# A change to a kernel

A Trainium2 kernel in Tile for eight cores. Each change is traced through the code before it is run; then its result is given, and at the end why.

## The inputs

From the reference program:

~~~python
kernel_name = 'mk_macaron_d1_jaxref_r8_251d3d'
~~~

The reference program's inputs, by name, type and shape, before any split over the cores:

~~~text
L0_attn_x: bfloat16 [4, 1024, 128]
L0_attn_w_attn: bfloat16 [384, 128]
L0_attn_b_attn: bfloat16 [384]
L0_attn_la_attn: bfloat16 [32, 128]
L0_attn_lb_attn: bfloat16 [384, 32]
L0_attn_w_proj: bfloat16 [128, 128]
L0_attn_b_proj: bfloat16 [128]
L0_attn_la_proj: bfloat16 [32, 128]
L0_attn_lb_proj: bfloat16 [128, 32]
L0_ffn_wg_red: bfloat16 [16, 128]
L0_ffn_wg: bfloat16 [8, 16]
L0_ffn_w1: bfloat16 [8, 128, 512]
L0_ffn_b1: bfloat16 [8, 512]
L0_ffn_w2: bfloat16 [8, 512, 128]
L0_ffn_b2: bfloat16 [8, 128]
~~~

## The kernel

This version passes the check below.

~~~python
import numpy as np
from concourse import mybir, bass
import concourse.replica_groups as rg
from concourse.libnrt import PhysicalAddress
BF = mybir.dt.bfloat16
F32 = mybir.dt.float32
I32 = mybir.dt.int32
AF = mybir.ActivationFunctionType
OP = mybir.AluOpType
AX = mybir.AxisListType
POOL = mybir.EngineType.Pool
PE = mybir.EngineType.PE
ACT = mybir.EngineType.Activation
NE = 8
SC = 1.0 / np.sqrt(8.0)
def input_shard_spec():
    return {"L0_attn_x": (("core_a", "core_b"), None, None)}
def _route(arm, rank):
    base = arm.logical - arm.logical % 8
    ph = rg.logical_to_physical_core_id(base + rank, arm.node_id_4)
    pa = PhysicalAddress.from_phys(ph, node_id=arm.node_id_4)
    return dict(pid=pa.pnc, routing_id=pa.rid, dma_engine_mask=rg.get_dma_mask_from_physical(int(arm) % 128, ph))
def kernel(tc, ins, outs):
    nc = tc.nc
    I = {k.replace("L0_", ""): v for k, v in ins.items()}
    with (
        tc.sbuf_pool(name="cst", bufs=1) as cst,
        tc.sbuf_pool(name="wk", bufs=2) as wk,
        tc.sbuf_pool(name="pp", bufs=10) as pp,
        tc.psum_pool(name="psS", bufs=2) as psS,
        tc.psum_pool(name="psY", bufs=2) as psY,
        tc.psum_pool(name="psM", bufs=2) as psM,
    ):
        def mf32(nm):
            return psM.tile([128, 512], F32, name=nm, tag="M")
        def mbf(nm):
            return psM.tile([128, 1024], BF, name=nm, tag="M")
        identf = cst.tile([128, 128], F32, name="identf")
        nc.gpsimd.memset(identf[:], 1.0)
        nc.gpsimd.affine_select(out=identf[:], in_=identf[:], pattern=[[1, 128]], base=0, channel_multiplier=-1, compare_op=OP.is_equal, fill=0.0)
        Tb = cst.tile([128, 128], BF, name="Tb")
        nc.gpsimd.affine_select(out=Tb[:], in_=identf[:], pattern=[[0, 128]], base=-127, channel_multiplier=1, compare_op=OP.not_equal, fill=-1.0)
        zz = cst.tile([128, 512], BF, name="zz")
        nc.vector.memset(zz[:], 0.0)
        pid = nc.sync.partition_id()
        par = nc.sync.snap(pid % 2)
        xb = cst.tile([128, 4, 128], BF, name="xb")
        xv = I["attn_x"][0].rearrange("(t i two) c -> i t two c", two=2, i=128)
        w1s = cst.tile([128, NE, 512], BF, name="w1s")
        w1p = cst.tile([128, NE, 512], BF, name="w1p")
        w2s = cst.tile([128, NE, 4, 128], BF, name="w2s")
        wgr = cst.tile([16, 128], BF, name="wgr")
        wgs = cst.tile([NE, 16], BF, name="wgs")
        b2s = cst.tile([NE, 128], BF, name="b2s")
        for e in range(0, NE, 2):
            nc.scalar.dma_start(out=w1s[:, e:e + 2], in_=I["ffn_w1"][e:e + 2].rearrange("e c h -> c e h"))
        nc.sync.dma_start(out=xb[:, 0:2], in_=xv[:, 0:2, bass.ds(par, 1), :])
        nc.sync.dma_start(out=wgr[:], in_=I["ffn_wg_red"][:, :])
        nc.sync.dma_start(out=wgs[:], in_=I["ffn_wg"][:, :])
        nc.sync.dma_start(out=xb[:, 2:4], in_=xv[:, 2:4, bass.ds(par, 1), :])
        for e in range(0, NE, 2):
            nc.sync.dma_start(out=w2s[:, e:e + 2], in_=I["ffn_w2"][e:e + 2].rearrange("e (p j) c -> p e (j c)", p=128).rearrange("p e (j c) -> p e j c", c=128))
        nc.gpsimd.dma_start(out=w1p[127:128], in_=I["ffn_b1"][:, :].unsqueeze(0))
        misc = np.zeros((128, 4 + 16 + 2), np.float32)
        for j in range(4):
            misc[:, j] = (np.arange(128) // 8) % 4 == j
        misc[:, 4:20] = np.tile(np.arange(8, 0, -1), 2)[None, :]
        misc[:, 20:22] = 1.0
        misc[1, 20] = 0.0
        misc_d = nc.inline_tensor(misc, "c_misc")
        misc = cst.tile([128, 20], F32, name="misc")
        nc.gpsimd.dma_start(out=misc[:], in_=misc_d[:, 0:20])
        nc.gpsimd.dma_start(out=b2s[:], in_=I["ffn_b2"][:, :])
        wat = cst.tile([128, 3, 128], BF, name="wat")
        nc.gpsimd.dma_start(out=wat[:], in_=I["attn_w_attn"].rearrange("(a p) c -> p a c", p=128))
        lbt = cst.tile([128, 3, 32], BF, name="lbt")
        nc.gpsimd.dma_start(out=lbt[:], in_=I["attn_lb_attn"].rearrange("(a p) c -> p a c", p=128))
        la = cst.tile([32, 128], BF, name="la")
        nc.gpsimd.dma_start(out=la[:], in_=I["attn_la_attn"][:, :])
        wpt = cst.tile([128, 128], BF, name="wpt")
        nc.sync.dma_start(out=wpt[:], in_=I["attn_w_proj"][:, :])
        lbp = cst.tile([128, 32], BF, name="lbp")
        nc.sync.dma_start(out=lbp[:], in_=I["attn_lb_proj"][:, :])
        lap = cst.tile([32, 128], BF, name="lap")
        nc.sync.dma_start(out=lap[:], in_=I["attn_la_proj"][:, :])
        bat = cst.tile([1, 384], BF, name="bat")
        nc.sync.dma_start(out=bat[:], in_=I["attn_b_attn"][:].unsqueeze(0))
        bpr = cst.tile([1, 128], BF, name="bpr")
        nc.sync.dma_start(out=bpr[:], in_=I["attn_b_proj"][:].unsqueeze(0))
        v0 = cst.tile([128, 1], F32, name="v0")
        nc.sync.dma_start(out=v0[:], in_=misc_d[:, 20:22][:, bass.ds(par, 1)])
        ident = cst.tile([128, 128], BF, name="ident")
        nc.vector.tensor_copy(ident[:], identf[:])
        onesb = cst.tile([1, 128], BF, name="onesb")
        nc.vector.memset(onesb[:], 1.0)
        meanf = cst.tile([128, 128], F32, name="meanf")
        nc.vector.memset(meanf[:], 1.0 / 128)
        xnf = []
        for a in range(4):
            t_ = cst.tile([128, 2, 128], BF, name=f"xnf{a}")
            nc.vector.memset(t_[:, :, 127:128], 1.0)
            xnf.append(t_)
        rev = misc[:, 4:20].rearrange("p (t e) -> p t e", t=2)
        vs = cst.tile([128, 8, 16, 9], BF, name="vs")
        nc.gpsimd.memset(vs[:], 1.0)
        xpeer = cst.tile([128, 520], BF, name="xpeer")
        nc.gpsimd.memset(xpeer[:], 0)
        gath = cst.tile([128, 4, 4, 2, 128], BF, name="gath")
        nc.gpsimd.memset(gath[:], 0)
        nc.scalar.preload_act_table(AF.Gelu)
        pz = psM.tile([128, 512], F32, name="pz", tag="M")
        for _ in range(6):
            nc.tensor.matmul(pz[:], lhsT=zz[:, 0:128], rhs=zz[:], start=True, stop=True, skip_group_check=True)
        def w1prep(es):
            n = len(es)
            pu = psS.tile([128, 2, 512], F32, name="puw", tag="S") if n == 2 else psM.tile([128, 1, 512], F32, name="puw1", tag="M")
            for k, e in enumerate(es):
                nc.tensor.matmul(pu[:, k], lhsT=Tb[:], rhs=w1s[:, e], start=True, stop=True, skip_group_check=True)
            if n == 2:
                nc.scalar.activation(w1p[0:127, es[0]:es[0] + 2], pu[0:127], AF.Copy)
            else:
                nc.vector.tensor_copy(w1p[0:127, es[0]], pu[0:127, 0])
        def rsqrt(v, shape, nm):
            yi = wk.tile(shape, I32, name="yi" + nm)
            t = wk.tile(shape, F32, name="nt" + nm)
            nc.vector.tensor_scalar(out=yi[:], in0=v.bitcast(I32), scalar1=1, scalar2=None, op0=OP.logical_shift_right)
            nc.vector.tensor_scalar(out=yi[:], in0=yi[:], scalar1=-1.0, scalar2=float(0x5F1FFFF9), op0=OP.mult, op1=OP.add)
            y = yi[:].bitcast(F32)
            K = 0.703952253
            for a0, a1 in ((-1.0, 2.38924456), (-0.5 * K ** 3, 1.5 * K)):
                nc.vector.tensor_mul(t[:], y, y)
                nc.vector.scalar_tensor_tensor(out=t[:], in0=t[:], scalar=a0, in1=v, op0=OP.mult, op1=OP.mult)
                nc.vector.scalar_tensor_tensor(out=y, in0=t[:], scalar=a1, in1=y, op0=OP.add, op1=OP.mult)
            return y
        wc = cst.tile([128, 8], F32, name="wc")
        def gate_w():
            wgf = cst.tile([NE, 16], F32, name="wgf")
            nc.vector.tensor_copy(wgf[:], wgs[:])
            wsq = cst.tile([NE, 16], F32, name="wsq")
            nc.vector.tensor_mul(wsq[:], wgf[:], wgf[:])
            wss = cst.tile([NE, 1], F32, name="wss")
            nc.vector.tensor_reduce(out=wss[:], in_=wsq[:], axis=AX.X, op=OP.add)
            nc.vector.tensor_scalar_max(wss[:], wss[:], 1e-8)
            wrs = rsqrt(wss[:], [NE, 1], "wg")
            nc.vector.tensor_scalar_mul(wgf[:], wgf[:], wrs)
            yield
            psw = mf32("psw")
            nc.tensor.transpose(psw[0:16, 0:8], wgf[:], identf[0:8, 0:8])
            yield
            wgT = cst.tile([16, 8], F32, name="wgT")
            nc.vector.tensor_copy(wgT[:], psw[0:16, 0:8])
            wgrf = cst.tile([16, 128], F32, name="wgrf")
            nc.vector.tensor_copy(wgrf[:], wgr[:])
            nc.tensor.matmul(psw[:, 8:16], lhsT=wgrf[:], rhs=wgT[:], start=True, stop=True)
            wc0 = cst.tile([128, 8], F32, name="wc0")
            nc.vector.tensor_copy(wc0[:], psw[:, 8:16])
            yield
            nc.tensor.matmul(psw[:, 16:24], lhsT=meanf[:], rhs=wc0[:], start=True, stop=True)
            nc.vector.tensor_sub(wc[:], wc0[:], psw[:, 16:24])
        def ln(xf, h, nm, dst, ncol, res, gap=0):
            st = wk.tile([128, 2, 6], F32, name="st" + nm)
            mv = wk.tile([128, 2, 2], F32, name="mv" + nm)
            for k in range(2):
                nc.vector.bn_stats(out=st[:, k], in_=xf[:, 2 * h + k])
                nc.vector.bn_aggr(out=mv[:, k], in_=st[:, k])
            ve = wk.tile([128, 2], F32, name="ve" + nm)
            nc.vector.tensor_scalar_add(ve[:], mv[:, :, 1], 1e-5)
            y = rsqrt(ve[:], [128, 2], nm)
            for k in range(2):
                nc.vector.tensor_scalar(out=dst[:, k, 0:ncol], in0=xf[:, 2 * h + k, 0:ncol], scalar1=mv[:, k, 0:1], scalar2=y[:, k:k + 1], op0=OP.subtract, op1=OP.mult)
            res["rs"] = y
            for _ in range(gap):
                yield
            ptr = mbf("ptr")
            for k in range(2):
                nc.tensor.transpose(ptr[:, 128 * k:128 * k + 128], dst[:, k], ident[:])
            xnT = wk.tile([128, 256], BF, name="xnT" + nm)
            nc.vector.tensor_copy(xnT[:], ptr[:, 0:256])
            res["xnT"] = xnT
        def gating(xf, h, nm, bf, res):
            pt = mbf("ptx") if bf else mf32("ptx")
            for k in range(2):
                nc.tensor.transpose(pt[:, 128 * k:128 * k + 128], xf[:, 2 * h + k], (ident if bf else identf)[:])
            xT = wk.tile([128, 256], F32, name="xT" + nm)
            nc.vector.tensor_copy(xT[:], pt[:, 0:256])
            yield
            plg = mf32("plg")
            for k in range(2):
                nc.tensor.matmul(plg[:, 8 * k:8 * k + 8], lhsT=xT[:, 128 * k:128 * k + 128], rhs=wc[:], start=True, stop=True, skip_group_check=True)
            lg = wk.tile([128, 2, NE], F32, name="lg" + nm)
            nc.vector.tensor_copy(lg[:], plg[:, 0:16].rearrange("p (t e) -> p t e", t=2))
            mx = wk.tile([128, 2], F32, name="mx" + nm)
            nc.vector.tensor_reduce(out=mx[:], in_=lg[:], axis=AX.X, op=OP.max)
            d = wk.tile([128, 2, NE], F32, name="d" + nm)
            nc.vector.tensor_sub(d[:], lg[:], mx[:].unsqueeze(2).to_broadcast([128, 2, NE]))
            ds = wk.tile([128, 2, NE], F32, name="ds" + nm)
            nc.vector.tensor_mul(ds[:], d[:], res["rs"].unsqueeze(2).to_broadcast([128, 2, NE]))
            eq = wk.tile([128, 2, NE], F32, name="eq" + nm)
            nc.vector.scalar_tensor_tensor(out=eq[:], in0=d[:], scalar=0.0, in1=rev, op0=OP.is_equal, op1=OP.mult)
            m2 = wk.tile([128, 2], F32, name="m2" + nm)
            nc.vector.tensor_reduce(out=m2[:], in_=eq[:], axis=AX.X, op=OP.max)
            oh = wk.tile([128, 2, NE], BF, name="oh" + nm)
            nc.vector.tensor_tensor(out=oh[:], in0=eq[:], in1=m2[:].unsqueeze(2).to_broadcast([128, 2, NE]), op=OP.is_equal)
            yield
            th = wk.tile([128, 2, NE], F32, name="th" + nm)
            nc.scalar.activation(th[:], ds[:], AF.Tanh, scale=0.5)
            pot = mbf("pot")
            for k in range(2):
                nc.tensor.transpose(pot[0:8, 128 * k:128 * k + 128], oh[:, k], ident[:])
            ohT = wk.tile([8, 256], BF, name="ohT" + nm)
            nc.vector.tensor_copy(ohT[:], pot[0:8, 0:256])
            den = wk.tile([128, 2, NE], F32, name="den" + nm)
            nc.vector.tensor_scalar(out=den[:], in0=th[:], scalar1=-1.0, scalar2=1.0, op0=OP.mult, op1=OP.add)
            nc.vector.reciprocal(den[:], den[:])
            nc.vector.scalar_tensor_tensor(out=th[:], in0=th[:], scalar=1.0, in1=den[:], op0=OP.add, op1=OP.mult)
            sm = wk.tile([128, 2], F32, name="sm" + nm)
            nc.vector.tensor_reduce(out=sm[:], in_=th[:], axis=AX.X, op=OP.add)
            nc.vector.tensor_scalar_mul(sm[:], sm[:], 2.0)
            nc.vector.reciprocal(sm[:], sm[:])
            fac = wk.tile([128, 2, NE], F32, name="fac" + nm)
            nc.vector.tensor_mul(fac[:], oh[:], sm[:].unsqueeze(2).to_broadcast([128, 2, NE]))
            yield
            pb = mf32("pb")
            acc = wk.tile([128, 2, 128], F32, name="acc" + nm)
            for k in range(2):
                nc.tensor.matmul(pb[:, 128 * k:128 * k + 128], lhsT=ohT[:, 128 * k:128 * k + 128], rhs=b2s[:], start=True, stop=True, skip_group_check=True)
            for k in range(2):
                nc.vector.scalar_tensor_tensor(out=acc[:, k], in0=pb[:, 128 * k:128 * k + 128], scalar=sm[:, k:k + 1], in1=xf[:, 2 * h + k], op0=OP.mult, op1=OP.add)
            res["acc"] = acc
            res["fac"] = fac
        def ffn_main(res, xo_of, hook):
            hhs = {}
            def up(e):
                pu = psS.tile([128, 2, 512], F32, name="pu", tag="S")
                for jj in range(4):
                    nc.tensor.matmul(pu[:, jj // 2, 256 * (jj % 2):256 * (jj % 2) + 256], lhsT=w1p[:, e].rearrange("c (p j) -> c j p", j=4)[:, jj], rhs=res["xnT"][:], start=True, stop=True, skip_group_check=True)
                hh = wk.tile([128, 4, 256], BF, name="hh", tag="hh", bufs=4)
                nc.scalar.activation(hh[:], pu[:].rearrange("p a (b c) -> p (a b) c", b=2), AF.Gelu)
                hhs[e] = hh
            up(0)
            pend = []
            for e in range(NE):
                if e + 1 < NE:
                    up(e + 1)
                hh = hhs[e]
                if e % 2 == 0:
                    po = psY.tile([128, 2, 2, 128], F32, name="po", tag="Y")
                for k in range(2):
                    for jj in range(4):
                        nc.tensor.matmul(po[:, e % 2, k], lhsT=hh[:, jj, 128 * k:128 * k + 128], rhs=w2s[:, e, jj], start=(jj == 0), stop=(jj == 3), skip_group_check=True)
                    pend.append((e, k, po))
                hook(e)
                if "fac" in res:
                    for e_, k, po_ in pend:
                        fac, acc = res["fac"], res["acc"]
                        nc.vector.scalar_tensor_tensor(out=acc[:, k] if e_ < NE - 1 else xo_of(k), in0=po_[:, e_ % 2, k], scalar=fac[:, k, e_:e_ + 1], in1=acc[:, k], op0=OP.mult, op1=OP.add)
                    pend = []
        def fold(wsrc, n, lbsrc, lasrc, dst):
            ptr = psM.tile([128, 2, 512], BF, name="ptrw", tag="M")
            for a in range(n):
                nc.tensor.transpose(ptr[:, 0, 128 * a:128 * a + 128], wsrc[:, a], ident[:])
                nc.tensor.transpose(ptr[0:32, 1, 128 * a:128 * a + 128], lbsrc[:, a], ident[:])
            lbT = wk.tile([32, 384], BF, name="lbT")
            nc.vector.tensor_scalar_mul(lbT[:, 0:128 * n], ptr[0:32, 1, 0:128 * n], 0.5)
            wT = wk.tile([128, 384], BF, name="wT")
            nc.vector.tensor_copy(wT[:, 0:128 * n], ptr[:, 0, 0:128 * n])
            yield
            pf = mf32("pf")
            nc.tensor.matmul(pf[:, 0:128 * n], lhsT=lasrc[:], rhs=lbT[:, 0:128 * n], start=True, stop=True)
            nc.vector.tensor_add(dst, pf[:, 0:128 * n], wT[:, 0:128 * n])
        AT = cst.tile([128, 384], BF, name="AT")
        PT = cst.tile([128, 128], BF, name="PT")
        bqc = cst.tile([128, 2], F32, name="bqc")
        bbc = cst.tile([128, 2, 128], F32, name="bbc")
        def attn_prep():
            yield from fold(wat, 3, lbt, la, AT[:])
            yield
            yield from fold(wpt[:].unsqueeze(1), 1, lbp[:].unsqueeze(1), lap, PT[:])
            yield
            pbq = mf32("pbq")
            for a, s in enumerate((0, 256)):
                nc.tensor.matmul(pbq[:, a:a + 1], lhsT=bat[:, s:s + 128], rhs=onesb[:, 0:1], start=True, stop=True, skip_group_check=True)
            nc.vector.tensor_copy(bqc[:], pbq[:, 0:2])
            bvc = cst.tile([128, 1], BF, name="bvc")
            nc.vector.tensor_copy(bvc[:], bqc[:, 1:2])
            yield
            nc.tensor.matmul(pbq[0:1, 128:256], lhsT=bvc[:], rhs=PT[:], start=True, stop=True, skip_group_check=True)
            pbv = cst.tile([1, 128], BF, name="pbv")
            nc.vector.tensor_copy(pbv[:], pbq[0:1, 128:256])
            yield
            nc.tensor.matmul(pbq[:, 256:384], lhsT=onesb[:], rhs=bpr[:], start=True, stop=False, skip_group_check=True)
            nc.tensor.matmul(pbq[:, 256:384], lhsT=onesb[:], rhs=pbv[:], start=False, stop=True, skip_group_check=True)
            for k in range(2):
                nc.vector.tensor_copy(bbc[:, k], pbq[:, 256:384])
        x1 = cst.tile([128, 4, 128], F32, name="x1")
        x1b = cst.tile([128, 4, 128], F32, name="x1b")
        x2 = cst.tile([128, 4, 128], F32, name="x2")
        xall = cst.tile([128, 8, 64, 2], BF, name="xall")
        qm = [cst.tile([128, 4, 256], BF, name=f"qm{h}") for h in range(2)]
        kT = [cst.tile([128, 4, 128], BF, name=f"kT{h}") for h in range(2)]
        def run(g):
            for _ in g:
                pass
        class Q:
            def __init__(self, *g):
                self.g = list(g)
            def step(self, n=1):
                for _ in range(n):
                    while self.g:
                        try:
                            next(self.g[0])
                            break
                        except StopIteration:
                            self.g.pop(0)
            def drain(self):
                while self.g:
                    self.step()
        def wait(n):
            for _ in range(n):
                yield
        with tc.manual_schedule(engines={PE, ACT}), tc.collective(replica_groups=[list(range(8))], shared_outs=[xpeer[:], gath[:]], sems=4) as cc:
            def lnb(h, gap):
                xn = wk.tile([128, 2, 128], BF, name="xnb")
                res = {}
                yield from ln(x1, h, "b", xn, 128, res, gap)
                xnT = res["xnT"]
                for arm in tc.SwitchCoreId([POOL], n=128):
                    sh = arm.logical % 2
                    cc.remote_dma(xpeer[:, 256 * h + sh:256 * h + sh + 256], xnT[:], remote_sem=cc.sems[h], **_route(arm, (arm.logical % 8) ^ 1))
                cc.wait_inc(cc.sems[h], 16, acquire=[xpeer[:, 256 * h:256 * h + 257]])
                nc.vector.tensor_copy(xall[:, 4 * h:4 * h + 4, :, 0], xnT[:].rearrange("p (m i) -> p m i", m=4))
                yield
                pq = mf32("pq")
                nc.tensor.matmul(pq[:, 0:256], lhsT=AT[:, 0:128], rhs=xnT[:], start=True, stop=True)
                qf = wk.tile([128, 256], BF, name="qf")
                nc.vector.tensor_scalar_add(qf[:], pq[:, 0:256], bqc[:, 0:1])
                for jj in range(4):
                    nc.vector.tensor_scalar_mul(qm[h][:, jj], qf[:], misc[:, jj:jj + 1])
                nc.gpsimd.tensor_add(x1b[:, 2 * h:2 * h + 2], x1[:, 2 * h:2 * h + 2], bbc[:])
                yield
            def kv(h):
                nc.vector.tensor_copy(xall[:, 4 * h:4 * h + 4, :, 1], xpeer[:, 256 * h:256 * h + 256].rearrange("p (m i) -> p m i", m=4))
                pk = mf32("pk")
                nc.tensor.matmul(pk[:], lhsT=AT[:, 128:256], rhs=xall[:, 4 * h:4 * h + 4].rearrange("p m i s -> p (m i s)"), start=True, stop=True)
                nc.vector.tensor_copy(kT[h][:].rearrange("p m i -> p (m i)"), pk[:])
                pv_ = mf32("pv")
                for k in range(4):
                    nc.tensor.matmul(pv_[:, 128 * k:128 * k + 128], lhsT=xall[:, 4 * h + k].rearrange("p i s -> p (i s)"), rhs=AT[:, 256:384], start=True, stop=True, skip_group_check=True)
                nc.vector.tensor_copy(vs[:, 4 * h:4 * h + 4, :, 0:8], pv_[:].rearrange("p (m h d) -> p m h d", m=4, h=16))
                if h == 0:
                    nc.vector.tensor_scalar_mul(vs[:, 0], vs[:, 0], v0[:])
                yield
            def attn(h, hook):
                ya = psY.tile([128, 2, 16, 9], F32, name="ya", tag="Y")
                b0 = 4 * h
                def piece(S, b, off, r, jj, m):
                    q0 = max(0, 64 * (m - b0))
                    n = 256 - q0
                    nc.tensor.matmul(S[:, b, off:off + n], lhsT=kT[m // 4][32 * r:32 * r + 32, m % 4], rhs=qm[h][32 * r:32 * r + 32, jj, q0:256], start=True, stop=True, skip_group_check=True)
                    return off + n
                def causal(ap, n):
                    nc.gpsimd.affine_select(out=ap, in_=ap, pattern=[[0, n], [2, 64]], base=1, channel_multiplier=-1, compare_op=OP.is_ge, fill=0.0)
                loc = {}
                def shared(rp):
                    S = psS.tile([128, 2, 512], F32, name="S", tag="S")
                    P = pp.tile([128, 2, 512], BF, name="Psh", tag="Psh", bufs=2)
                    for jj in range(4):
                        for b, r in enumerate(rp):
                            piece(S, b, 128 * jj, r, jj, b0 + 2)
                            loc[(r, jj, b0 + 2)] = (P, b, 128 * jj)
                    nc.scalar.activation(P[:], S[:], AF.Exp, scale=SC)
                    causal(P[:].rearrange("p b (j i) -> p (b j) i", j=4)[:, :, 0:64], 8)
                def tile_(rp, jj, ms):
                    S = psS.tile([128, 2, 512], F32, name="S", tag="S")
                    P = pp.tile([128, 2, 512], BF, name="P", tag="P")
                    offs = [0, 0]
                    for m in ms:
                        for b, r in enumerate(rp):
                            loc[(r, jj, m)] = (P, b, offs[b])
                            offs[b] = piece(S, b, offs[b], r, jj, m)
                    nc.scalar.activation(P[:], S[:], AF.Exp, scale=SC)
                    if ms[0] == b0:
                        for off in (0, 256, 448):
                            causal(P[:, :, off:off + 64], 2)
                def pv(r, jj, u):
                    hd = 4 * r + jj
                    dst = ya[:, u, hd]
                    ms = list(range(0, b0 + 2 * u + 2))
                    for m in ms:
                        Pt, b, off = loc[(r, jj, m)]
                        q0 = 128 * u - max(0, 64 * (m - b0))
                        if q0 >= 0:
                            nc.tensor.matmul(dst, lhsT=Pt[:, b, off + q0:off + q0 + 128], rhs=vs[:, m, hd], start=(m == 0), stop=(m == ms[-1]), skip_group_check=True)
                        else:
                            nc.tensor.matmul(dst[64:128], lhsT=Pt[:, b, off:off + 64], rhs=vs[:, m, hd], start=False, stop=True, skip_group_check=True)
                steps = []
                pend = []
                for rp in ((0, 1), (2, 3)):
                    steps.append((lambda rp=rp: shared(rp), []))
                    for jj in range(4):
                        tl = ([[0, 1], [2, 3]] if h else []) + [[b0, b0 + 1, b0 + 3]]
                        for n_, ms in enumerate(tl):
                            last = n_ == len(tl) - 1
                            steps.append((lambda rp=rp, jj=jj, ms=ms: tile_(rp, jj, ms), [(r, jj, u) for r in rp for u in range(2)] if last else []))
                LAG = 2
                for n_, (f, pvs) in enumerate(steps):
                    f()
                    pend.append([n_, pvs])
                    if n_ >= LAG:
                        for a_ in pend.pop(0)[1]:
                            pv(*a_)
                    hook(n_)
                for _, pvs in pend:
                    for a_ in pvs:
                        pv(*a_)
                return ya
            def proj(h, ya):
                rec = wk.tile([128, 2, 16], F32, name="rec")
                nc.vector.reciprocal(rec[:], ya[:, :, :, 8])
                yb = wk.tile([128, 2, 128], BF, name="yb")
                nc.vector.tensor_mul(yb[:].rearrange("p u (h d) -> p (u h) d", h=16), ya[:, :, :, 0:8].rearrange("p u h d -> p (u h) d"), rec[:].rearrange("p u h -> p (u h)").unsqueeze(2).to_broadcast([128, 32, 8]))
                yield
                pyt = mbf("pyt")
                for u in range(2):
                    nc.tensor.transpose(pyt[:, 128 * u:128 * u + 128], yb[:, u], ident[:])
                yT = wk.tile([128, 256], BF, name="yT")
                nc.vector.tensor_copy(yT[:], pyt[:, 0:256])
                yield
                pw = mf32("pw")
                for u in range(2):
                    nc.tensor.matmul(pw[:, 128 * u:128 * u + 128], lhsT=yT[:, 128 * u:128 * u + 128], rhs=PT[:], start=True, stop=True, skip_group_check=True)
                nc.vector.tensor_add(x2[:, 2 * h:2 * h + 2].rearrange("p t c -> p (t c)"), pw[:, 0:256], x1b[:, 2 * h:2 * h + 2].rearrange("p t c -> p (t c)"))
            def send(h):
                for arm in tc.SwitchCoreId([POOL], n=128):
                    r = arm.logical % 8
                    if r != 0:
                        for t in (2 * h, 2 * h + 1):
                            cc.remote_dma(gath[:, r // 2, t, r % 2], gath[:, 0, t, 0], remote_sem=cc.sems[2 + h], **_route(arm, 0))
                    else:
                        tot = 0
                        for k in range(1, 8):
                            s = rg.logical_to_physical_core_id(arm.logical + k, arm.node_id_4)
                            tot += 2 * bin(rg.get_dma_mask_from_physical(s, int(arm) % 128)).count("1")
                        cc.wait_inc(cc.sems[2 + h], tot, acquire=[gath[:, :, 2 * h:2 * h + 2]])
                for b in range(4):
                    o = outs[0][b].rearrange("(t i two) c -> i t (two c)", two=2, i=128)[:, 2 * h:2 * h + 2]
                    (nc.sync, nc.scalar)[b % 2].dma_start(out=o, in_=gath[:, b, 2 * h:2 * h + 2].rearrange("p t s c -> p t (s c)"))
            R = [{} for _ in range(4)]
            w1prep([0, 1])
            w1prep([2, 3])
            w1prep([4, 5])
            run(ln(xb, 0, "a0", xnf[0], 127, R[0]))
            w1prep([6])
            w1prep([7])
            q = Q(gate_w(), gating(xb, 0, "a0", True, R[0]), ln(xb, 1, "a1", xnf[1], 127, R[1], 1), gating(xb, 1, "a1", True, R[1]))
            ffn_main(R[0], lambda k: x1[:, k], lambda e: q.step(2 if e < 5 else 1))
            q.drain()
            q = Q(attn_prep(), lnb(0, 1), kv(0))
            ffn_main(R[1], lambda k: x1[:, 2 + k], lambda e: q.step(2 if e < 3 else 1))
            q.drain()
            q = Q(lnb(1, 4), kv(1))
            ya0 = attn(0, lambda n: q.step() if n >= 1 else None)
            q.drain()
            q = Q(proj(0, ya0), ln(x2, 0, "c0", xnf[2], 127, R[2], 3), gating(x2, 0, "c0", False, R[2]))
            ya1 = attn(1, lambda n: q.step() if n >= 2 else None)
            q.drain()
            q = Q(proj(1, ya1), ln(x2, 1, "c1", xnf[3], 127, R[3], 2), gating(x2, 1, "c1", False, R[3]))
            ffn_main(R[2], lambda k: gath[:, 0, k, 0], lambda e: q.step())
            q.drain()
            send(0)
            ffn_main(R[3], lambda k: gath[:, 0, 2 + k, 0], lambda e: None)
            send(1)
~~~

## The check

Each version is built for the chip and then run in the instruction-level simulator with its race detector on. The run must end, and the outputs must be finite and agree with the reference within bounds. A version can fail by a data race, a semaphore race, a deadlock, NaN or inf, wrong values, a read of memory that it has not written, or a refusal by the build. The simulator fills memory that was never written with NaN and refuses most reads of bytes that still belong to an earlier tile. Tile gives a tile its slot at its first write; tiles of one tag take their slots in the order in which the code first writes them, while other ready work may be reordered; a deadlock over slots is found when the kernel is built. The race detector takes semaphore waits and drains, with what follows from them, as order. Queue order serves between TensorE's matmuls and transposes, except in the row-tile case below; on another engine it does not order a compute instruction's write after an earlier compute instruction's read, whatever the distance. It also counts as data races, when nothing orders them, two engines on one PSUM bank and 32-partition quadrant, reads included; two matmuls from different row tiles of one tiling mode into one bank and quadrant; and two Pool instructions in which different Q7 cores both read or both write the same 16 partitions, the cores being counted from each operand's start partition. A wait on an engine's compute instruction covers its earlier compute instructions. Most reads of SBUF or PSUM bytes last written under another tensor's name are refused, padding included.

## Change 1, to the kernel above

~~~diff
--- before.py
+++ after.py
@@ -38,6 +38,8 @@
         identf = cst.tile([128, 128], F32, name="identf")
         nc.gpsimd.memset(identf[:], 1.0)
         nc.gpsimd.affine_select(out=identf[:], in_=identf[:], pattern=[[1, 128]], base=0, channel_multiplier=-1, compare_op=OP.is_equal, fill=0.0)
+        ident = cst.tile([128, 128], BF, name="ident")
+        nc.gpsimd.tensor_copy(ident[:], identf[:])
         Tb = cst.tile([128, 128], BF, name="Tb")
         nc.gpsimd.affine_select(out=Tb[:], in_=identf[:], pattern=[[0, 128]], base=-127, channel_multiplier=1, compare_op=OP.not_equal, fill=-1.0)
         zz = cst.tile([128, 512], BF, name="zz")
@@ -61,15 +63,15 @@
         for e in range(0, NE, 2):
             nc.sync.dma_start(out=w2s[:, e:e + 2], in_=I["ffn_w2"][e:e + 2].rearrange("e (p j) c -> p e (j c)", p=128).rearrange("p e (j c) -> p e j c", c=128))
         nc.gpsimd.dma_start(out=w1p[127:128], in_=I["ffn_b1"][:, :].unsqueeze(0))
-        misc = np.zeros((128, 4 + 16 + 2), np.float32)
+        misc = np.zeros((128, 4 + 32 + 2), np.float32)
         for j in range(4):
             misc[:, j] = (np.arange(128) // 8) % 4 == j
-        misc[:, 4:20] = np.tile(np.arange(8, 0, -1), 2)[None, :]
-        misc[:, 20:22] = 1.0
-        misc[1, 20] = 0.0
+        misc[:, 4:36] = np.tile(np.arange(8, 0, -1), 4)[None, :]
+        misc[:, 36:38] = 1.0
+        misc[1, 36] = 0.0
         misc_d = nc.inline_tensor(misc, "c_misc")
-        misc = cst.tile([128, 20], F32, name="misc")
-        nc.gpsimd.dma_start(out=misc[:], in_=misc_d[:, 0:20])
+        misc = cst.tile([128, 36], F32, name="misc")
+        nc.gpsimd.dma_start(out=misc[:], in_=misc_d[:, 0:36])
         nc.gpsimd.dma_start(out=b2s[:], in_=I["ffn_b2"][:, :])
         wat = cst.tile([128, 3, 128], BF, name="wat")
         nc.gpsimd.dma_start(out=wat[:], in_=I["attn_w_attn"].rearrange("(a p) c -> p a c", p=128))
@@ -88,19 +90,15 @@
         bpr = cst.tile([1, 128], BF, name="bpr")
         nc.sync.dma_start(out=bpr[:], in_=I["attn_b_proj"][:].unsqueeze(0))
         v0 = cst.tile([128, 1], F32, name="v0")
-        nc.sync.dma_start(out=v0[:], in_=misc_d[:, 20:22][:, bass.ds(par, 1)])
-        ident = cst.tile([128, 128], BF, name="ident")
-        nc.vector.tensor_copy(ident[:], identf[:])
+        nc.sync.dma_start(out=v0[:], in_=misc_d[:, 36:38][:, bass.ds(par, 1)])
         onesb = cst.tile([1, 128], BF, name="onesb")
         nc.vector.memset(onesb[:], 1.0)
-        meanf = cst.tile([128, 128], F32, name="meanf")
-        nc.vector.memset(meanf[:], 1.0 / 128)
         xnf = []
         for a in range(4):
             t_ = cst.tile([128, 2, 128], BF, name=f"xnf{a}")
             nc.vector.memset(t_[:, :, 127:128], 1.0)
             xnf.append(t_)
-        rev = misc[:, 4:20].rearrange("p (t e) -> p t e", t=2)
+        rev = misc[:, 4:36].rearrange("p (t e) -> p t e", t=4)
         vs = cst.tile([128, 8, 16, 9], BF, name="vs")
         nc.gpsimd.memset(vs[:], 1.0)
         xpeer = cst.tile([128, 520], BF, name="xpeer")
@@ -120,52 +118,37 @@
                 nc.scalar.activation(w1p[0:127, es[0]:es[0] + 2], pu[0:127], AF.Copy)
             else:
                 nc.vector.tensor_copy(w1p[0:127, es[0]], pu[0:127, 0])
-        def rsqrt(v, shape, nm):
-            yi = wk.tile(shape, I32, name="yi" + nm)
-            t = wk.tile(shape, F32, name="nt" + nm)
-            nc.vector.tensor_scalar(out=yi[:], in0=v.bitcast(I32), scalar1=1, scalar2=None, op0=OP.logical_shift_right)
-            nc.vector.tensor_scalar(out=yi[:], in0=yi[:], scalar1=-1.0, scalar2=float(0x5F1FFFF9), op0=OP.mult, op1=OP.add)
-            y = yi[:].bitcast(F32)
-            K = 0.703952253
-            for a0, a1 in ((-1.0, 2.38924456), (-0.5 * K ** 3, 1.5 * K)):
-                nc.vector.tensor_mul(t[:], y, y)
-                nc.vector.scalar_tensor_tensor(out=t[:], in0=t[:], scalar=a0, in1=v, op0=OP.mult, op1=OP.mult)
-                nc.vector.scalar_tensor_tensor(out=y, in0=t[:], scalar=a1, in1=y, op0=OP.add, op1=OP.mult)
-            return y
         wc = cst.tile([128, 8], F32, name="wc")
         def gate_w():
-            wgf = cst.tile([NE, 16], F32, name="wgf")
-            nc.vector.tensor_copy(wgf[:], wgs[:])
             wsq = cst.tile([NE, 16], F32, name="wsq")
-            nc.vector.tensor_mul(wsq[:], wgf[:], wgf[:])
+            nc.vector.tensor_mul(wsq[:], wgs[:], wgs[:])
             wss = cst.tile([NE, 1], F32, name="wss")
             nc.vector.tensor_reduce(out=wss[:], in_=wsq[:], axis=AX.X, op=OP.add)
-            nc.vector.tensor_scalar_max(wss[:], wss[:], 1e-8)
-            wrs = rsqrt(wss[:], [NE, 1], "wg")
-            nc.vector.tensor_scalar_mul(wgf[:], wgf[:], wrs)
+            nc.gpsimd.tensor_scalar(out=wss[:], in0=wss[:], scalar1=1e-8, scalar2=-0.5, op0=OP.max, op1=OP.pow)
+            wrm = cst.tile([16, 1], F32, name="wrm")
+            nc.vector.tensor_reduce(out=wrm[:], in_=wgr[:], axis=AX.X, op=OP.add)
+            nc.vector.tensor_scalar_mul(wrm[:], wrm[:], 1.0 / 128)
+            wgrf = cst.tile([16, 128], F32, name="wgrf")
+            nc.vector.tensor_scalar(out=wgrf[:], in0=wgr[:], scalar1=wrm[:], scalar2=None, op0=OP.subtract)
+            wgf = cst.tile([NE, 16], F32, name="wgf")
+            nc.vector.tensor_scalar_mul(wgf[:], wgs[:], wss[:])
             yield
             psw = mf32("psw")
             nc.tensor.transpose(psw[0:16, 0:8], wgf[:], identf[0:8, 0:8])
-            yield
             wgT = cst.tile([16, 8], F32, name="wgT")
             nc.vector.tensor_copy(wgT[:], psw[0:16, 0:8])
-            wgrf = cst.tile([16, 128], F32, name="wgrf")
-            nc.vector.tensor_copy(wgrf[:], wgr[:])
+            yield
             nc.tensor.matmul(psw[:, 8:16], lhsT=wgrf[:], rhs=wgT[:], start=True, stop=True)
-            wc0 = cst.tile([128, 8], F32, name="wc0")
-            nc.vector.tensor_copy(wc0[:], psw[:, 8:16])
-            yield
-            nc.tensor.matmul(psw[:, 16:24], lhsT=meanf[:], rhs=wc0[:], start=True, stop=True)
-            nc.vector.tensor_sub(wc[:], wc0[:], psw[:, 16:24])
+            nc.vector.tensor_copy(wc[:], psw[:, 8:16])
         def ln(xf, h, nm, dst, ncol, res, gap=0):
             st = wk.tile([128, 2, 6], F32, name="st" + nm)
             mv = wk.tile([128, 2, 2], F32, name="mv" + nm)
             for k in range(2):
                 nc.vector.bn_stats(out=st[:, k], in_=xf[:, 2 * h + k])
                 nc.vector.bn_aggr(out=mv[:, k], in_=st[:, k])
-            ve = wk.tile([128, 2], F32, name="ve" + nm)
-            nc.vector.tensor_scalar_add(ve[:], mv[:, :, 1], 1e-5)
-            y = rsqrt(ve[:], [128, 2], nm)
+            yt = wk.tile([128, 2], F32, name="rs" + nm)
+            nc.gpsimd.tensor_scalar(out=yt[:], in0=mv[:, :, 1], scalar1=1e-5, scalar2=-0.5, op0=OP.add, op1=OP.pow)
+            y = yt[:]
             for k in range(2):
                 nc.vector.tensor_scalar(out=dst[:, k, 0:ncol], in0=xf[:, 2 * h + k, 0:ncol], scalar1=mv[:, k, 0:1], scalar2=y[:, k:k + 1], op0=OP.subtract, op1=OP.mult)
             res["rs"] = y
@@ -177,57 +160,62 @@
             xnT = wk.tile([128, 256], BF, name="xnT" + nm)
             nc.vector.tensor_copy(xnT[:], ptr[:, 0:256])
             res["xnT"] = xnT
-        def gating(xf, h, nm, bf, res):
-            pt = mbf("ptx") if bf else mf32("ptx")
-            for k in range(2):
-                nc.tensor.transpose(pt[:, 128 * k:128 * k + 128], xf[:, 2 * h + k], (ident if bf else identf)[:])
-            xT = wk.tile([128, 256], F32, name="xT" + nm)
-            nc.vector.tensor_copy(xT[:], pt[:, 0:256])
+        def gating(xf, ts, nm, bf, rss, ress):
+            n = len(ts)
+            xTs = []
+            for a in range(0, n, 2):
+                pt = mbf("ptx") if bf else mf32("ptx")
+                for k in range(2):
+                    nc.tensor.transpose(pt[:, 128 * k:128 * k + 128], xf[:, ts[a + k]], (ident if bf else identf)[:])
+                xT = wk.tile([128, 256], F32, name=f"xT{a}" + nm)
+                nc.vector.tensor_copy(xT[:], pt[:, 0:256])
+                xTs.append(xT)
             yield
             plg = mf32("plg")
-            for k in range(2):
-                nc.tensor.matmul(plg[:, 8 * k:8 * k + 8], lhsT=xT[:, 128 * k:128 * k + 128], rhs=wc[:], start=True, stop=True, skip_group_check=True)
-            lg = wk.tile([128, 2, NE], F32, name="lg" + nm)
-            nc.vector.tensor_copy(lg[:], plg[:, 0:16].rearrange("p (t e) -> p t e", t=2))
-            mx = wk.tile([128, 2], F32, name="mx" + nm)
-            nc.vector.tensor_reduce(out=mx[:], in_=lg[:], axis=AX.X, op=OP.max)
-            d = wk.tile([128, 2, NE], F32, name="d" + nm)
-            nc.vector.tensor_sub(d[:], lg[:], mx[:].unsqueeze(2).to_broadcast([128, 2, NE]))
-            ds = wk.tile([128, 2, NE], F32, name="ds" + nm)
-            nc.vector.tensor_mul(ds[:], d[:], res["rs"].unsqueeze(2).to_broadcast([128, 2, NE]))
-            eq = wk.tile([128, 2, NE], F32, name="eq" + nm)
-            nc.vector.scalar_tensor_tensor(out=eq[:], in0=d[:], scalar=0.0, in1=rev, op0=OP.is_equal, op1=OP.mult)
-            m2 = wk.tile([128, 2], F32, name="m2" + nm)
+            for a in range(n):
+                nc.tensor.matmul(plg[:, 8 * a:8 * a + 8], lhsT=xTs[a // 2][:, 128 * (a % 2):128 * (a % 2) + 128], rhs=wc[:], start=True, stop=True, skip_group_check=True)
+            pl = plg[:, 0:8 * n].rearrange("p (t e) -> p t e", t=n)
+            bc = [128, n, NE]
+            mx = wk.tile([128, n], F32, name="mx" + nm)
+            nc.vector.tensor_reduce(out=mx[:], in_=pl, axis=AX.X, op=OP.max)
+            d = wk.tile(bc, F32, name="d" + nm)
+            nc.vector.tensor_sub(d[:], pl, mx[:].unsqueeze(2).to_broadcast(bc))
+            eq = wk.tile(bc, F32, name="eq" + nm)
+            nc.vector.scalar_tensor_tensor(out=eq[:], in0=d[:], scalar=0.0, in1=rev[:, 0:n], op0=OP.is_equal, op1=OP.mult)
+            ds = wk.tile(bc, F32, name="ds" + nm)
+            for a, rs in enumerate(rss):
+                nc.vector.tensor_mul(ds[:, 2 * a:2 * a + 2], d[:, 2 * a:2 * a + 2], rs.unsqueeze(2).to_broadcast([128, 2, NE]))
+            m2 = wk.tile([128, n], F32, name="m2" + nm)
             nc.vector.tensor_reduce(out=m2[:], in_=eq[:], axis=AX.X, op=OP.max)
-            oh = wk.tile([128, 2, NE], BF, name="oh" + nm)
-            nc.vector.tensor_tensor(out=oh[:], in0=eq[:], in1=m2[:].unsqueeze(2).to_broadcast([128, 2, NE]), op=OP.is_equal)
-            yield
-            th = wk.tile([128, 2, NE], F32, name="th" + nm)
+            oh = wk.tile(bc, BF, name="oh" + nm)
+            nc.vector.tensor_tensor(out=oh[:], in0=eq[:], in1=m2[:].unsqueeze(2).to_broadcast(bc), op=OP.is_equal)
+            yield
+            yield
+            th = wk.tile(bc, F32, name="th" + nm)
             nc.scalar.activation(th[:], ds[:], AF.Tanh, scale=0.5)
             pot = mbf("pot")
-            for k in range(2):
-                nc.tensor.transpose(pot[0:8, 128 * k:128 * k + 128], oh[:, k], ident[:])
-            ohT = wk.tile([8, 256], BF, name="ohT" + nm)
-            nc.vector.tensor_copy(ohT[:], pot[0:8, 0:256])
-            den = wk.tile([128, 2, NE], F32, name="den" + nm)
-            nc.vector.tensor_scalar(out=den[:], in0=th[:], scalar1=-1.0, scalar2=1.0, op0=OP.mult, op1=OP.add)
-            nc.vector.reciprocal(den[:], den[:])
-            nc.vector.scalar_tensor_tensor(out=th[:], in0=th[:], scalar=1.0, in1=den[:], op0=OP.add, op1=OP.mult)
-            sm = wk.tile([128, 2], F32, name="sm" + nm)
+            for a in range(n):
+                nc.tensor.transpose(pot[0:8, 128 * a:128 * a + 128], oh[:, a], ident[:])
+            ohT = wk.tile([8, 128 * n], BF, name="ohT" + nm)
+            nc.vector.tensor_copy(ohT[:], pot[0:8, 0:128 * n])
+            nc.vector.tensor_scalar(out=th[:], in0=th[:], scalar1=-1.0, scalar2=1.0, op0=OP.mult, op1=OP.add)
+            nc.vector.reciprocal(th[:], th[:])
+            sm = wk.tile([128, n], F32, name="sm" + nm)
             nc.vector.tensor_reduce(out=sm[:], in_=th[:], axis=AX.X, op=OP.add)
-            nc.vector.tensor_scalar_mul(sm[:], sm[:], 2.0)
+            nc.vector.tensor_scalar(out=sm[:], in0=sm[:], scalar1=4.0, scalar2=-16.0, op0=OP.mult, op1=OP.add)
             nc.vector.reciprocal(sm[:], sm[:])
-            fac = wk.tile([128, 2, NE], F32, name="fac" + nm)
-            nc.vector.tensor_mul(fac[:], oh[:], sm[:].unsqueeze(2).to_broadcast([128, 2, NE]))
+            fac = wk.tile(bc, F32, name="fac" + nm)
+            nc.vector.tensor_mul(fac[:], oh[:], sm[:].unsqueeze(2).to_broadcast(bc))
             yield
             pb = mf32("pb")
-            acc = wk.tile([128, 2, 128], F32, name="acc" + nm)
-            for k in range(2):
-                nc.tensor.matmul(pb[:, 128 * k:128 * k + 128], lhsT=ohT[:, 128 * k:128 * k + 128], rhs=b2s[:], start=True, stop=True, skip_group_check=True)
-            for k in range(2):
-                nc.vector.scalar_tensor_tensor(out=acc[:, k], in0=pb[:, 128 * k:128 * k + 128], scalar=sm[:, k:k + 1], in1=xf[:, 2 * h + k], op0=OP.mult, op1=OP.add)
-            res["acc"] = acc
-            res["fac"] = fac
+            acc = wk.tile([128, n, 128], F32, name="acc" + nm)
+            for a in range(n):
+                nc.tensor.matmul(pb[:, 128 * a:128 * a + 128], lhsT=ohT[:, 128 * a:128 * a + 128], rhs=b2s[:], start=True, stop=True, skip_group_check=True)
+            for a in range(n):
+                nc.vector.scalar_tensor_tensor(out=acc[:, a], in0=pb[:, 128 * a:128 * a + 128], scalar=sm[:, a:a + 1], in1=xf[:, ts[a]], op0=OP.mult, op1=OP.add)
+            for a, res in enumerate(ress):
+                res["acc"] = acc[:, 2 * a:2 * a + 2]
+                res["fac"] = fac[:, 2 * a:2 * a + 2]
         def ffn_main(res, xo_of, hook):
             hhs = {}
             def up(e):
@@ -382,37 +370,34 @@
                     if ms[0] == b0:
                         for off in (0, 256, 448):
                             causal(P[:, :, off:off + 64], 2)
-                def pv(r, jj, u):
-                    hd = 4 * r + jj
-                    dst = ya[:, u, hd]
-                    ms = list(range(0, b0 + 2 * u + 2))
-                    for m in ms:
+                def pvs(keys):
+                    full, part = [], []
+                    for r, jj, m in keys:
                         Pt, b, off = loc[(r, jj, m)]
-                        q0 = 128 * u - max(0, 64 * (m - b0))
-                        if q0 >= 0:
-                            nc.tensor.matmul(dst, lhsT=Pt[:, b, off + q0:off + q0 + 128], rhs=vs[:, m, hd], start=(m == 0), stop=(m == ms[-1]), skip_group_check=True)
-                        else:
-                            nc.tensor.matmul(dst[64:128], lhsT=Pt[:, b, off:off + 64], rhs=vs[:, m, hd], start=False, stop=True, skip_group_check=True)
+                        hd = 4 * r + jj
+                        for u in range(2):
+                            q0 = 128 * u - max(0, 64 * (m - b0))
+                            if q0 >= 0:
+                                full.append((ya[:, u, hd], Pt[:, b, off + q0:off + q0 + 128], vs[:, m, hd]))
+                            elif q0 == -64:
+                                part.append((ya[64:128, u, hd], Pt[:, b, off:off + 64], vs[:, m, hd]))
+                    for dst, lhsT, rhs in full + part:
+                        nc.tensor.matmul(dst, lhsT=lhsT, rhs=rhs, start=False, stop=True, skip_group_check=True)
+                nc.tensor.matmul(ya[:].rearrange("p u h d -> p (u h d)"), lhsT=zz[:, 0:128], rhs=zz[:, 0:288], start=True, stop=True, skip_group_check=True)
                 steps = []
-                pend = []
                 for rp in ((0, 1), (2, 3)):
-                    steps.append((lambda rp=rp: shared(rp), []))
+                    steps.append((lambda rp=rp: shared(rp), [(r, jj, b0 + 2) for jj in range(4) for r in rp]))
                     for jj in range(4):
-                        tl = ([[0, 1], [2, 3]] if h else []) + [[b0, b0 + 1, b0 + 3]]
-                        for n_, ms in enumerate(tl):
-                            last = n_ == len(tl) - 1
-                            steps.append((lambda rp=rp, jj=jj, ms=ms: tile_(rp, jj, ms), [(r, jj, u) for r in rp for u in range(2)] if last else []))
+                        for ms in ([[0, 1], [2, 3]] if h else []) + [[b0, b0 + 1, b0 + 3]]:
+                            steps.append((lambda rp=rp, jj=jj, ms=ms: tile_(rp, jj, ms), [(r, jj, m) for m in ms for r in rp]))
                 LAG = 2
-                for n_, (f, pvs) in enumerate(steps):
+                for n_, (f, _) in enumerate(steps):
                     f()
-                    pend.append([n_, pvs])
                     if n_ >= LAG:
-                        for a_ in pend.pop(0)[1]:
-                            pv(*a_)
+                        pvs(steps[n_ - LAG][1])
                     hook(n_)
-                for _, pvs in pend:
-                    for a_ in pvs:
-                        pv(*a_)
+                for n_ in range(len(steps) - LAG, len(steps)):
+                    pvs(steps[n_][1])
                 return ya
             def proj(h, ya):
                 rec = wk.tile([128, 2, 16], F32, name="rec")
@@ -446,25 +431,36 @@
                     o = outs[0][b].rearrange("(t i two) c -> i t (two c)", two=2, i=128)[:, 2 * h:2 * h + 2]
                     (nc.sync, nc.scalar)[b % 2].dma_start(out=o, in_=gath[:, b, 2 * h:2 * h + 2].rearrange("p t s c -> p t (s c)"))
             R = [{} for _ in range(4)]
+            def gating_l(h):
+                yield from gating(x2, [2 * h, 2 * h + 1], f"c{h}", False, [R[2 + h]["rs"]], [R[2 + h]])
+            la_ = ln(xb, 0, "a0", xnf[0], 127, R[0], 1)
+            next(la_)
+            gw = gate_w()
+            next(gw)
             w1prep([0, 1])
             w1prep([2, 3])
+            next(gw)
+            run(gw)
             w1prep([4, 5])
-            run(ln(xb, 0, "a0", xnf[0], 127, R[0]))
-            w1prep([6])
-            w1prep([7])
-            q = Q(gate_w(), gating(xb, 0, "a0", True, R[0]), ln(xb, 1, "a1", xnf[1], 127, R[1], 1), gating(xb, 1, "a1", True, R[1]))
-            ffn_main(R[0], lambda k: x1[:, k], lambda e: q.step(2 if e < 5 else 1))
+            run(la_)
+            run(ln(xb, 1, "a1", xnf[1], 127, R[1]))
+            q = Q(gating(xb, [0, 1, 2, 3], "a", True, [R[0]["rs"], R[1]["rs"]], [R[0], R[1]]))
+            def hook_a(e):
+                q.step(2 if e == 0 else 1)
+                if e in (1, 2):
+                    w1prep([5 + e])
+            ffn_main(R[0], lambda k: x1[:, k], hook_a)
             q.drain()
             q = Q(attn_prep(), lnb(0, 1), kv(0))
-            ffn_main(R[1], lambda k: x1[:, 2 + k], lambda e: q.step(2 if e < 3 else 1))
+            ffn_main(R[1], lambda k: x1[:, 2 + k], lambda e: q.step(2 if e == 0 else 1))
             q.drain()
             q = Q(lnb(1, 4), kv(1))
             ya0 = attn(0, lambda n: q.step() if n >= 1 else None)
             q.drain()
-            q = Q(proj(0, ya0), ln(x2, 0, "c0", xnf[2], 127, R[2], 3), gating(x2, 0, "c0", False, R[2]))
+            q = Q(proj(0, ya0), ln(x2, 0, "c0", xnf[2], 127, R[2], 3), wait(1), gating_l(0))
             ya1 = attn(1, lambda n: q.step() if n >= 2 else None)
             q.drain()
-            q = Q(proj(1, ya1), ln(x2, 1, "c1", xnf[3], 127, R[3], 2), gating(x2, 1, "c1", False, R[3]))
+            q = Q(proj(1, ya1), ln(x2, 1, "c1", xnf[3], 127, R[3], 2), gating_l(1))
             ffn_main(R[2], lambda k: gath[:, 0, k, 0], lambda e: q.step())
             q.drain()
             send(0)
~~~

### Trace

1. The hunks in order.
- `ident` moves up and is made by `nc.gpsimd.tensor_copy`.
- `misc` grows to 38 columns, its tile to 36; `v0` reads columns 36:38.
- `meanf` goes; `rev` becomes a [128, 4, 8] view.
- `rsqrt` goes; `gate_w` and `ln` use a Pool `tensor_scalar` with `OP.pow`; `gate_w` centres `wgr` instead of the product.
- `gating` takes a tile list `ts`, two `ptx` tiles when n=4, a new softmax sum, and hands out slices of `acc` and `fac`.
- `attn`: `pvs` accumulates per step into `ya` after a zeroing matmul.
- Driver: `gw` and both first `ln` calls run early, `w1prep([6])` and `([7])` move into `hook_a`, and `wait(1)` and `gating_l` are added.

2. `ident`: `identf` is finished by the Pool `affine_select` before the copy, and both operands start at partition 0, so each core handles its own 16 partitions. Both operands are SBUF. The first PE reader of `ident` comes far later, and Tile orders it. `Tb` still reads `identf`, not `ident`.

3. `misc`: `np.tile(np.arange(8, 0, -1), 4)` has 32 values for columns 4..35. The DMA takes 0:36 into a 36-wide tile. Columns 36 and 37 hold 1 except `misc[1, 36] = 0.0`, the same pair `v0` chose from at 20:22. `misc[:, 4:36]` splits as t=4, e=8. `qm` still uses columns 0..3.

4. Are removed names still read? `meanf` occurred only in `gate_w`; `rsqrt` only in `gate_w` and `ln`. `lg`, `den` and `wc0` have no remaining reader. `wait` was already defined.

5. `gate_w` algebra. Before: wc[c,e] = Σr wgr[r,c]·wgT[r,e] minus its mean over c. Now each row r loses mean_c wgr[r,c], held in `wrm` [16,1] as sum/128. The mean is linear, so wc is equal up to fp32 rounding. `wss` = max(ss, 1e-8)^-0.5 replaces the Newton steps; `wgf = wgs * wss` has one scalar per expert partition. Operands are SBUF with fp32 reduce outputs. `psw[0:16, 0:8]` is read before `psw[:, 8:16]` is written, and `start=True` there clears bits, not data.

6. Is the Pool `pow` sound? `mv[:, :, 1]` is an SBUF fp32 view of [128,2], and `yt` is [128,2], so PSUM is not touched. var+1e-5 is positive, hence no NaN from the power. The Trainium skill does not say which ALU operations Pool takes in this form; the printed lines show only SBUF operands and immediates. This remains an open point of modest weight.

7. Does a Pool `pow` behind a Pool wait make a cross-core cycle? In `lnb`, the order is `ln` (with pow), `remote_dma`, `cc.wait_inc(cc.sems[h], 16, ...)`. A peer's send needs its own pow, traced ahead of its own wait. Later pows (c0, c1) may sit behind `sems[1]`, but nobody's send 0 or 1 needs them. In `send(0)`, rank 0 waits on ranks that need nothing further from rank 0. No cycle forms, and the counts are unchanged.

8. Softmax: with t = tanh(ds/2), exp(ds) = 2/(1-t) - 1. Σexp = 2S - 8, where S = Σ1/(1-t). The code forms 4S - 16 = 2Σexp, then its reciprocal, matching the old `sm`. ds ≤ 0 gives t ≤ 0, so 1-t lies in [1,2] and S ≥ 4.5, which makes the divisor at least 2. Finite and correct.

9. `gating` with n=4: `plg` uses 32 columns; `pot` uses 512 of 1024 bf16; `pb` uses 4·128 = 512 fp32, exactly one bank. `d` takes one PSUM input, `pl`, and an SBUF broadcast. For `rss` a=0 fills ds 0:2, a=1 fills 2:4. `res["acc"] = acc[:, 2 * a:2 * a + 2]` is indexed as before by `ffn_main`. With x2, n=2, `ts=[2h, 2h+1]`, `rev[:, 0:2]`; `gating_l` fetches `R[2 + h]["rs"]` only once started, after `ln`.

10. psM has two slots and PE order is fixed. Early sequence: pz, psw, ptr, ptr. psw survives one yield, across which only `puw` on tag S is written. Then ptx0, ptx1, plg, puw1(6), pot, puw1(7), pb. Each has its readers emitted before the tile two later needs the slot: plg needs ptx0, freed by copy `xT`; pot needs plg, freed by `mx` and `d`. No reader waits for a later PE instruction.

11. psY during `ffn_main(R[0])`: the hook at e=0 makes two steps, e=1 the empty one, e=2 tanh and `pot`, e=3 `pb` with `fac`. At e=3 the pending list for po(0) and po(2) drains, then e=4 writes the third po. `w1prep([6])` and `([7])` come at e=1 and 2; `up(6)` comes at e=5, so w1p is written first. For R[1], `fac` already exists. The R[2] po at e=2 needs ya1's slot, whose readers come in `proj(1)` at the e=0 hook.

12. `pvs` coverage, h=0, b0=0. m=0: u=0 q0=0 full, u=1 q0=128 full. m=1: u=0 q0=-64 part, u=1 q0=64, reading off+64..off+192 of a 192-wide piece. m=2: u=0 q0=-128 skipped, u=1 q0=0. m=3: u=1 part, 64 columns. h=1, m=0..3: q0=128u. This is the old set exactly. Offsets 256+192+64 = 512 also fit.

13. Does `start=False` everywhere lose sums? The zero matmul covers 2·16·9 = 288 fp32, one bank, on 128 partitions, with `start=True`. By the Trainium skill's PSUM page, it clears the bits, writes zeros and sets the bits, so each later `start=False` adds. No later `start=True` enters that bank while `ya` holds it. The parts at partitions 64:128 are another column tile but span the same 128 rows, so queue order serves.

14. Lag: pvs(n-2) runs after step n; the final loop covers the last two of 10 or 26 steps. At most three `P` tiles are live of 10, and the second `Psh` follows the first's reads. ya0's early zero write waits only on po reads already traced. In attn(0) the hooks write vs 4..7, while the reads use 0..3.

15. Weighing: the riskiest new access is the unstarted accumulation into `ya`, closed by the 288-column zeroing matmul. The softmax identity, slot orders and semaphore order hold. The residual doubt is Pool `pow` at build. The forecast is a pass.

Verdict before the run: it passes the check (chance of passing: 82 in 100).

### Result

The version was refused by the build.

~~~text
AssertionError: tensor_scalar on nc.gpsimd: op0=add and op1=pow must each be one of bypass, add, subtract, mult, max, min, is_equal, is_gt, is_ge, is_le, is_lt, the Pool engine's TENSOR_SCALAR op set (neuron-cc: NCC_IXCG966 "Instruction engine check failed (Pool)"; a bit-vector op pair is a Vector-engine-only form there, NCC_IBIR766). not_equal and the bit-vector ops run on nc.vector.tensor_scalar; divide, pow, mod and abs_max on neither engine's tensor_scalar
~~~

## Trying a fix

The message refuses an `nc.gpsimd` `tensor_scalar` because its pair is `op0=add` and `op1=pow`, and `pow` is outside the Pool engine's printed op set. That pair stands in `ln`, on the line that writes `yt[:]` from `mv[:, :, 1]`; the first `next(la_)` traces it before `gate_w` starts. The change set it off when it replaced `rsqrt`. `gate_w` holds the same slip with `op0=OP.max` and `op1=OP.pow` on `wss`. Step 6 left this admission open. The message allows `pow` on neither engine's `tensor_scalar`, so moving the lines to `nc.vector` would fail too. The repair has to supply x^-0.5 from accepted operations: the helper `rsqrt`, which the passing kernel built and checked, serves both places. The new centring, gating and accumulation stay.

~~~diff
--- before.py
+++ after.py
@@ -119,4 +119,16 @@
             else:
                 nc.vector.tensor_copy(w1p[0:127, es[0]], pu[0:127, 0])
+        def rsqrt(v, shape, nm):
+            yi = wk.tile(shape, I32, name="yi" + nm)
+            t = wk.tile(shape, F32, name="nt" + nm)
+            nc.vector.tensor_scalar(out=yi[:], in0=v.bitcast(I32), scalar1=1, scalar2=None, op0=OP.logical_shift_right)
+            nc.vector.tensor_scalar(out=yi[:], in0=yi[:], scalar1=-1.0, scalar2=float(0x5F1FFFF9), op0=OP.mult, op1=OP.add)
+            y = yi[:].bitcast(F32)
+            K = 0.703952253
+            for a0, a1 in ((-1.0, 2.38924456), (-0.5 * K ** 3, 1.5 * K)):
+                nc.vector.tensor_mul(t[:], y, y)
+                nc.vector.scalar_tensor_tensor(out=t[:], in0=t[:], scalar=a0, in1=v, op0=OP.mult, op1=OP.mult)
+                nc.vector.scalar_tensor_tensor(out=y, in0=t[:], scalar=a1, in1=y, op0=OP.add, op1=OP.mult)
+            return y
         wc = cst.tile([128, 8], F32, name="wc")
         def gate_w():
@@ -125,5 +137,6 @@
             wss = cst.tile([NE, 1], F32, name="wss")
             nc.vector.tensor_reduce(out=wss[:], in_=wsq[:], axis=AX.X, op=OP.add)
-            nc.gpsimd.tensor_scalar(out=wss[:], in0=wss[:], scalar1=1e-8, scalar2=-0.5, op0=OP.max, op1=OP.pow)
+            nc.vector.tensor_scalar_max(wss[:], wss[:], 1e-8)
+            wrs = rsqrt(wss[:], [NE, 1], "wg")
             wrm = cst.tile([16, 1], F32, name="wrm")
             nc.vector.tensor_reduce(out=wrm[:], in_=wgr[:], axis=AX.X, op=OP.add)
@@ -132,5 +145,5 @@
             nc.vector.tensor_scalar(out=wgrf[:], in0=wgr[:], scalar1=wrm[:], scalar2=None, op0=OP.subtract)
             wgf = cst.tile([NE, 16], F32, name="wgf")
-            nc.vector.tensor_scalar_mul(wgf[:], wgs[:], wss[:])
+            nc.vector.tensor_scalar_mul(wgf[:], wgs[:], wrs)
             yield
             psw = mf32("psw")
@@ -147,7 +160,7 @@
                 nc.vector.bn_stats(out=st[:, k], in_=xf[:, 2 * h + k])
                 nc.vector.bn_aggr(out=mv[:, k], in_=st[:, k])
-            yt = wk.tile([128, 2], F32, name="rs" + nm)
-            nc.gpsimd.tensor_scalar(out=yt[:], in0=mv[:, :, 1], scalar1=1e-5, scalar2=-0.5, op0=OP.add, op1=OP.pow)
-            y = yt[:]
+            ve = wk.tile([128, 2], F32, name="ve" + nm)
+            nc.vector.tensor_scalar_add(ve[:], mv[:, :, 1], 1e-5)
+            y = rsqrt(ve[:], [128, 2], nm)
             for k in range(2):
                 nc.vector.tensor_scalar(out=dst[:, k, 0:ncol], in0=xf[:, 2 * h + k, 0:ncol], scalar1=mv[:, k, 0:1], scalar2=y[:, k:k + 1], op0=OP.subtract, op1=OP.mult)
~~~

Both `OP.pow` lines are gone, and every restored instruction has the form that the passing kernel built. The `yi`, `nt` and `ve` tiles are at most two words wide per partition, under separate tags per `nm`, so `R[0]["rs"]` and `R[1]["rs"]` both survive until `gating`. The PE and ACT order is unchanged. What remains is a fault the build refusal hid, in the four-tile `gating`, the early driver order or the `start=False` sums into `ya`; their recount shows none. Chance of passing: 84 in 100.

The patched version passed the check.

The run confirms that the patched version builds and passes the check, though it was not run on a chip. The patch cures the fault: no `OP.pow` remains, in `ln` or in `gate_w`. It gives up one part of the change, the single Pool power in place of the `rsqrt` helper. The new centring, the four-tile `gating`, the driver order and the sums into `ya` passed only together, so no hunk is proven alone.

## Why change 1 failed

The rule comes from the build's message: each operation of a `tensor_scalar` must be in the set of the engine that runs it, and an operand's memory space or sign does not widen that set. Before the change, `rsqrt` protected both places. It started from a logical shift and a `mult`/`add` pair on `nc.vector`, then used multiplies and adds only, so no power was ever asked for.

On a chip. The build refuses this version, so no program exists and nothing reaches a chip.

The trace in hindsight. Step 6 went wrong. It asked "Is the Pool `pow` sound?", checked memory space and sign, and left "an open point of modest weight". Step 15 then forecast a pass over that point. SBUF operands and a positive base say nothing of whether the operation exists in that instruction on that engine. Step 5 accepted the `max`/`pow` line on its operands and value alone.

The printed code gave a warning: the removed `rsqrt` built the root from a shift, a multiply and Newton steps, and no line of the kernel before the change used `OP.pow`. That is a hint, not proof; the operation set itself appears in the message.

Step 7 calls `cc.wait_inc` a Pool wait. By default it executes nothing and holds no engine. Later accesses of the buffers in `acquire=` wait for the count, so later Pool work that depends on such an access is held by it. The step's finding that no cycle forms is not harmed. Step 10 places `puw` writes across `psw`'s yield. `w1prep([0, 1])` and `w1prep([2, 3])` precede the `next(gw)` that creates `psw`, and nothing runs between that call and `run(gw)`.

To carry over. When a change brings in an ALU operation, or moves one to another instruction or engine, check it against the operation set of that exact instruction on that engine. Where the set is unknown, the safe choice is an operation that the passing kernel already built in that instruction on that engine, as in the patched version's `rsqrt`.
